# Redistributing the threshold-search rounds and overlapping the phase boundaries of a raw-semaphore gated-MLP kernel

A Trainium2 kernel in raw Bass, reviewed for correctness before it was run.

## The reference

~~~python
import numpy as np
import jax
import jax.numpy as jnp
def _softmax(x, axis=-1):
    return jax.nn.softmax(x, axis=axis)
def _gelu(x):
    return jax.nn.gelu(x, approximate=True)
def _silu(x):
    return jax.nn.silu(x)
def _sigmoid(x):
    return jax.nn.sigmoid(x)
def _layernorm(x, axis=-1, eps=1e-05):
    m = jnp.mean(x, axis=axis, keepdims=True)
    v = jnp.var(x, axis=axis, keepdims=True)
    return (x - m) / jnp.sqrt(v + eps)
def _scatter_add(tgt, idx, src, axis=0):
    return tgt.at[idx].add(src)
def _segment_sum(src, seg, n):
    return jax.ops.segment_sum(src, seg, n)
kernel_name = 'mk_recurrent_d1_jaxref_r4_dbd21a'
def setup_inputs(seed: int=0):
    np.random.seed(seed)
    _w = jnp.asarray
    def _L0_attn_setup():
        import jax, jax.numpy as jnp
        import numpy as np
        K_FACTOR = 0.5
        key = jax.random.key(seed)
        k1, k2, k3, k4 = jax.random.split(key, 4)
        B, S, H, I = (1, 512, 1024, 2752)
        x = jax.random.normal(k1, (B, S, H), dtype=jnp.float32)
        w_gate = jax.random.normal(k2, (I, H), dtype=jnp.float32) * 0.02
        w_up = jax.random.normal(k3, (I, H), dtype=jnp.float32) * 0.02
        w_down = jax.random.normal(k4, (H, I), dtype=jnp.float32) * 0.02
        return {'x': x, 'w_gate': w_gate, 'w_up': w_up, 'w_down': w_down}
    _L0_attn_in = _L0_attn_setup()
    def _L0_ffn_setup():
        import jax, jax.numpy as jnp
        import numpy as np
        D = 1024
        F = 2752
        B, S = (4, 512)
        key = jax.random.key(seed)
        k_x, k_g, k_u, k_d = jax.random.split(key, 4)
        scale = 0.02
        return {'x': jax.random.normal(k_x, (B, S, D), dtype=jnp.float32), 'W_gate': jax.random.normal(k_g, (F, D), dtype=jnp.float32) * scale, 'W_up': jax.random.normal(k_u, (F, D), dtype=jnp.float32) * scale, 'W_down': jax.random.normal(k_d, (D, F), dtype=jnp.float32) * scale}
    _L0_ffn_in = _L0_ffn_setup()
    _d = {'L0_attn_x': _L0_attn_in['x'], 'L0_attn_w_gate': _L0_attn_in['w_gate'], 'L0_attn_w_up': _L0_attn_in['w_up'], 'L0_attn_w_down': _L0_attn_in['w_down'], 'L0_ffn_W_gate': _L0_ffn_in['W_gate'], 'L0_ffn_W_up': _L0_ffn_in['W_up'], 'L0_ffn_W_down': _L0_ffn_in['W_down']}
    _x0 = _d['L0_attn_x']
    _d['L0_attn_x'] = jax.random.normal(jax.random.fold_in(jax.random.key(seed), 1), (4, 512, 1024), dtype=_x0.dtype)
    del _x0
    return _d
def reference(L0_attn_x, L0_attn_w_gate, L0_attn_w_up, L0_attn_w_down, L0_ffn_W_gate, L0_ffn_W_up, L0_ffn_W_down):
    def _L0_attn_ref(x, w_gate, w_up, w_down):
        import jax, jax.numpy as jnp
        import numpy as np
        K_FACTOR = 0.5
        s = jax.nn.silu(jnp.einsum('bsh,ih->bsi', x, w_gate))
        B, S, I = s.shape
        k = int(K_FACTOR * I)
        _, idx = jax.lax.top_k(-jnp.abs(s), k)
        flat = s.reshape(B * S, I)
        rows = jnp.arange(B * S)[:, None]
        flat = flat.at[rows, idx.reshape(B * S, k)].set(0.0)
        s = flat.reshape(B, S, I)
        s = s * jnp.einsum('bsh,ih->bsi', x, w_up)
        return jnp.einsum('bsi,hi->bsh', s, w_down)
    def _L0_ffn_ref(x, W_gate, W_up, W_down):
        import jax, jax.numpy as jnp
        import numpy as np
        D = 1024
        F = 2752
        B, S = (4, 512)
        out_shape = x.shape[:-1] + (W_down.shape[0],)
        xt = x.reshape(-1, x.shape[-1])
        up = xt @ W_up.T
        gate = jax.nn.silu(xt @ W_gate.T)
        y = gate * up @ W_down.T
        return y.reshape(out_shape)
    x = L0_attn_x
    xn = _layernorm(x, axis=-1)
    s = _L0_attn_ref(xn, L0_attn_w_gate, L0_attn_w_up, L0_attn_w_down)
    g = _silu(_L0_ffn_ref(xn, L0_ffn_W_gate, L0_ffn_W_up, L0_ffn_W_down))
    x = x + s * g
    return x
_drawn_inputs = setup_inputs
def setup_inputs(seed=0):
    import zlib
    import numpy as np
    out = dict(_drawn_inputs(seed))
    spreads = {}
    factors = {}
    for name, (base, spread) in spreads.items():
        noise = np.random.default_rng([zlib.crc32(name.encode()), seed]).standard_normal(out[name].shape)
        drawn = base * np.exp(spread * noise) if base else spread * noise
        out[name] = jnp.asarray(drawn.astype(out[name].dtype))
    for name, factor in factors.items():
        out[name] = (out[name] * factor).astype(out[name].dtype)
    return out
~~~

## The kernel before

This version passed the check below.

~~~python
from contextlib import ExitStack
import concourse.bass as bass
from concourse import mybir
F32 = mybir.dt.float32
F32R = mybir.dt.float32r
U32 = mybir.dt.uint32
I16 = mybir.dt.int16
BF16 = mybir.dt.bfloat16
ALU = mybir.AluOpType
ACT = mybir.ActivationFunctionType
P = 128
TOKENS = 2048
H = 1024
I = 2752
K_ZERO = int(0.5 * I)
EPS = 1e-5
TB = 512
NB = TOKENS // TB
NT = TB // P
KC = H // P
SLAB = 344
NS = I // SLAB
NJ = -(-I // P)
IP = NJ * P
RING = 4
AHEAD = RING - 1
A_TILES = NS * KC
B_TILES = 2 * NJ
TILES = A_TILES + B_TILES + 2 * NJ
B0 = A_TILES
BD0 = B0 + B_TILES
AD0 = BD0 + NJ
ROUNDS = 31
BITS_B = NJ
BITS_D = ROUNDS - BITS_B
DVE_ROWS = 2
ACT_ROWS = NT - DVE_ROWS
LOOP4 = NJ // 4 - 1
assert NS * SLAB == I and A_TILES % RING == 0 and B0 % RING == 0 and BD0 % RING == 0
assert AD0 % RING == 2 and TILES % RING == 0 and NJ == 4 * LOOP4 + 6 and 2 * BITS_D < NJ
assert I % 2 == 0 and TOKENS % TB == 0
def build(nc, x, w_a, w_b, wd_b, wd_a, out):
    x_v = x.rearrange("(b t p) h -> b p t h", t=NT, p=P)
    out_v = out.rearrange("(b t p) h -> b p t h", t=NT, p=P)
    base = -(-nc.sbuf_base // 64) * 64
    names = iter(range(100))
    with ExitStack() as ctx:
        place = [base]
        def at(name, words_shape, dt, offset):
            return nc.alloc_sbuf_tensor_at(name, [P, *words_shape], dt, offset=offset)
        def take(nbytes):
            got = place[0]
            place[0] += -(-nbytes // 32) * 32
            assert place[0] <= nc.sbuf_usable_end, place[0]
            return got
        def sem(name):
            return ctx.enter_context(nc.semaphore(name))
        xn_at = take(2 * KC * TB * 4)
        xnT = at("xnT", [2, KC, TB], F32R, xn_at)
        hid_ring = at("hid_ring", [RING, 2, TB], F32R, xn_at)
        key_buf = at("key_buf", [NJ * TB], F32, take(NJ * TB * 4))
        keys = key_buf[:, 0:NT * I].rearrange("p (t i) -> p t i", t=NT)
        key_bits = keys.bitcast(U32)
        hid_a = key_buf[:, :].rearrange("p (j n) -> p j n", j=NJ)
        prods = at("prods", [NT, IP], F32, take(NT * IP * 4))
        hid_buf = at("hid_buf", [NJ * TB], F32, take(NJ * TB * 4))
        hid_b = hid_buf[:, :].rearrange("p (j n) -> p j n", j=NJ)
        silu_g = hid_buf[:, 0:NT * H].rearrange("p (t h) -> p t h", t=NT)
        x_res = hid_buf[:, NT * H:2 * NT * H].rearrange("p (t h) -> p t h", t=NT)
        ring_at = take(RING * 2 * H * 4)
        w_hi = [at(f"w_hi{q}", [H], F32R, ring_at + q * 8 * H) for q in range(RING)]
        w_lo = [at(f"w_lo{q}", [H], F32R, ring_at + q * 8 * H + 4 * H) for q in range(RING)]
        w_raw = [at(f"w_raw{q}", [H], F32, ring_at + q * 8 * H + 4 * H) for q in range(RING)]
        ranks = at("ranks", [I], I16, take(2 * I))
        signs = at("signs", [I], BF16, take(2 * I))
        ident = at("ident", [P], F32, take(4 * P))
        def small(name, shape, dt=F32):
            n = 4
            for s in shape:
                n *= s
            return at(name, shape, dt, take(n))
        stats = small("stats", [NT, 2, 6])
        mean_var = small("mean_var", [NT, 2])
        var = small("var", [NT])
        rstd = small("rstd", [NT])
        newton = small("newton", [NT])
        found = small("found", [NT], U32)
        bit = small("bit", [NT], U32)
        cand = small("cand", [NT], U32)
        accept = small("accept", [NT], U32)
        ones = small("ones", [NT], U32)
        counts = small("counts", [NT])
        limits = small("limits", [NT])
        sign_sum = small("sign_sum", [NT])
        need2 = small("need2", [1])
        found_f = found[:, :].bitcast(F32)
        cand_f = cand[:, :].bitcast(F32)
        ps = ctx.enter_context(nc.psum_tensor("ps", [P, 8, TB], F32))
        landed = [sem(f"landed{q}") for q in range(RING)]
        tiles_done = sem("tiles_done")
        hi_ready = sem("hi_ready")
        lo_ready = sem("lo_ready")
        x_landed = sem("x_landed")
        xres_landed = sem("xres_landed")
        ln_step = sem("ln_step")
        xn_normed = sem("xn_normed")
        xn_turned = sem("xn_turned")
        xn_hi = sem("xn_hi")
        xn_ready = sem("xn_ready")
        a_mm = sem("a_mm")
        a_silu = sem("a_silu")
        a_prod = sem("a_prod")
        a_free = sem("a_free")
        b_silu = sem("b_silu")
        b_free = sem("b_free")
        hid_hi = sem("hid_hi")
        hid_lo = sem("hid_lo")
        bd_mm = sem("bd_mm")
        g_ready = sem("g_ready")
        turned = sem("turned")
        ha_even = sem("ha_even")
        ha_odd = sem("ha_odd")
        ad_mm = sem("ad_mm")
        ad_free = sem("ad_free")
        out_ready = sem("out_ready")
        stored = sem("stored")
        sel_init = sem("sel_init")
        sel_step = sem("sel_step")
        cand_ready = sem("cand_ready")
        act_counted = sem("act_counted")
        chk_step = sem("chk_step")
        found_ready = sem("found_ready")
        signed = sem("signed")
        signs_used = sem("signs_used")
        tie_step = sem("tie_step")
        masked = sem("masked")
        ident_ready = sem("ident_ready")
        consts = sem("consts")
        hid_used = tiles_done
        block = ctx.enter_context(nc.Block())
        @block.sync
        def _(sp):
            sp.sem_inc(tiles_done, RING)
            sp.dma_start(prods[:, :, 0:H], x_v[0]).then_inc(x_landed, 16)
            def load(q, first, n, src):
                if not first:
                    sp.wait_ge(tiles_done, n + 1)
                width = src.shape[-1]
                sp.dma_start(w_raw[q][:, 0:width], src).then_inc(landed[q], 16)
            with sp.Fori(0, NB) as b:
                with sp.Fori(0, A_TILES // RING) as i:
                    for q in range(RING):
                        load(q, False, b * TILES + i * RING + q, w_a[bass.ds(i * RING + q, 1)].rearrange("o p n -> (o p) n"))
                with sp.Fori(0, B_TILES // RING) as i:
                    for q in range(RING):
                        load(q, False, b * TILES + (B0 + q) + i * RING, w_b[bass.ds(i * RING + q, 1)].rearrange("o p n -> (o p) n"))
                with sp.Fori(0, NJ // RING) as i:
                    for q in range(RING):
                        load(q, False, b * TILES + (BD0 + q) + i * RING, wd_b[bass.ds(i * RING + q, 1)].rearrange("o p n -> (o p) n"))
                for j in range(NJ // RING * RING, NJ):
                    load(j % RING, False, b * TILES + (BD0 + j), wd_b[j])
                for j in range(6):
                    load((AD0 + j) % RING, False, b * TILES + (AD0 + j), wd_a[j])
                sp.wait_ge(tiles_done, b * TILES + (AD0 + 2 + RING))
                sp.dma_start(x_res, x_v[bass.ds(b, 1)].rearrange("o p t h -> (o p) t h")).then_inc(xres_landed, 16)
                sp.dma_start(prods[:, :, 0:H], x_v[bass.ds((b + 1) % NB, 1)].rearrange("o p t h -> (o p) t h")).then_inc(x_landed, 16)
                with sp.Fori(0, (NJ - 6) // RING) as i:
                    for q in range(RING):
                        load(q, False, b * TILES + (AD0 + 6 + q) + i * RING, wd_a[bass.ds(i * RING + (6 + q), 1)].rearrange("o p n -> (o p) n"))
            for q in range(AHEAD):
                load(q, False, NB * TILES + q, w_a[q])
        @block.tensor
        def _(pe):
            def weights(n):
                pe.wait_ge(lo_ready, n + 1)
            def down(b, m, j, q, hid_n, mm):
                weights(b * TILES + m)
                pe.wait_ge(hid_lo, hid_n + 1)
                s = q[1]
                q = q[0]
                last = j == NJ - 1
                for t in range(NT):
                    hi = hid_ring[:, s, 0, t * P:(t + 1) * P]
                    lo = hid_ring[:, s, 1, t * P:(t + 1) * P]
                    for half in range(2):
                        pe.matmul(ps[:, 2 * t + half, :], hi, w_hi[q][:, half * TB:(half + 1) * TB],
                                  start=(j == 0), stop=False)
                    for half in range(2):
                        pe.matmul(ps[:, 2 * t + half, :], hi, w_lo[q][:, half * TB:(half + 1) * TB],
                                  start=False, stop=False)
                    for half in range(2):
                        ins = pe.matmul(ps[:, 2 * t + half, :], lo, w_hi[q][:, half * TB:(half + 1) * TB],
                                        start=False, stop=last)
                    if last and t < NT - 1:
                        ins.then_inc(mm, 1)
                ins.then_inc(tiles_done, 1)
            pe.wait_ge(ident_ready, 2)
            with pe.Fori(0, NB) as b:
                pe.wait_ge(xn_normed, b * NT + NT)
                for k in range(KC):
                    pe.wait_ge(ad_free, b * NT + (k // 2 + 1))
                    for t in range(NT):
                        ins = pe.transpose(ps[:, k, t * P:(t + 1) * P], prods[:, t, k * P:(k + 1) * P], ident[:, :])
                    ins.then_inc(xn_turned, 1)
                with pe.Fori(0, NS) as s:
                    for k in range(KC):
                        q = k % RING
                        weights(b * TILES + s * KC + k)
                        for t in range(NT):
                            if k == 0:
                                pe.wait_ge(a_free, b * (NS * NT) + s * NT + (t + 1))
                                pe.wait_ge(xn_ready, b * KC + (2 * t + 2))
                            hi = xnT[:, 0, k, t * P:(t + 1) * P]
                            lo = xnT[:, 1, k, t * P:(t + 1) * P]
                            gate, up = slice(0, SLAB), slice(SLAB, 2 * SLAB)
                            first, last = k == 0, k == KC - 1
                            pe.matmul(ps[:, 2 * t, 0:SLAB], hi, w_hi[q][:, gate], start=first, stop=False)
                            pe.matmul(ps[:, 2 * t, 0:SLAB], hi, w_lo[q][:, gate], start=False, stop=False)
                            pe.matmul(ps[:, 2 * t + 1, 0:SLAB], hi, w_hi[q][:, up], start=first, stop=False)
                            pe.matmul(ps[:, 2 * t + 1, 0:SLAB], hi, w_lo[q][:, up], start=False, stop=False)
                            pe.matmul(ps[:, 2 * t, 0:SLAB], lo, w_hi[q][:, gate], start=False, stop=last)
                            ins = pe.matmul(ps[:, 2 * t + 1, 0:SLAB], lo, w_hi[q][:, up], start=False, stop=last)
                            if last and t < NT - 1:
                                ins.then_inc(a_mm, 1)
                        ins.then_inc(tiles_done, 1)
                with pe.Fori(0, NJ // 2) as i:
                    for c in range(2):
                        pe.wait_ge(b_free, b * NJ + i * 2 + (c + 1))
                        pe.wait_ge(a_free, b * (NS * NT) + (NS * NT + c + 1))
                        for u in range(2):
                            q = 2 * c + u
                            weights(b * TILES + i * RING + (B0 + q))
                            for k in range(KC):
                                hi = w_hi[q][:, k * P:(k + 1) * P]
                                lo = w_lo[q][:, k * P:(k + 1) * P]
                                pe.matmul(ps[:, q, :], hi, xnT[:, 0, k, :], start=(k == 0), stop=False)
                                pe.matmul(ps[:, q, :], hi, xnT[:, 1, k, :], start=False, stop=False)
                                ins = pe.matmul(ps[:, q, :], lo, xnT[:, 0, k, :], start=False, stop=(k == KC - 1))
                            ins.then_inc(tiles_done, 1)
                pe.wait_ge(b_free, b * NJ + (NJ + 2))
                pe.wait_ge(a_free, b * (NS * NT) + (NS * NT + NT))
                for j in range(RING):
                    down(b, BD0 + j, j, (j % RING, j % RING), b * (2 * NJ) + j, bd_mm)
                with pe.Fori(1, LOOP4) as i:
                    for r in range(RING):
                        down(b, i * RING + (BD0 + r), None, (r, r), b * (2 * NJ) + i * RING + r, bd_mm)
                for j in range(LOOP4 * RING, NJ):
                    down(b, BD0 + j, j, (j % RING, j % RING), b * (2 * NJ) + j, bd_mm)
                pe.wait_ge(masked, b * NT + NT)
                for j in range(NJ):
                    if j < 8:
                        pe.wait_ge(g_ready, b * NT + (j // 2 + 1))
                    else:
                        pe.wait_ge((ha_even, ha_odd)[j % 2], b * (NJ // 2) + (j - 8) // 2 + 1)
                    for t in range(NT):
                        ins = pe.transpose(ps[:, j % 8, t * P:(t + 1) * P], prods[:, t, j * P:(j + 1) * P], ident[:, :])
                    ins.then_inc(turned, 1)
                pe.wait_ge(ha_even, b * (NJ // 2) + NJ // 2)
                pe.wait_ge(ha_odd, b * (NJ // 2) + NJ // 2)
                for j in range(RING):
                    down(b, AD0 + j, j, ((j + 2) % RING, j % RING), b * (2 * NJ) + (NJ + j), ad_mm)
                with pe.Fori(1, LOOP4) as i:
                    for r in range(RING):
                        down(b, i * RING + (AD0 + r), None, ((r + 2) % RING, r), b * (2 * NJ) + i * RING + (NJ + r), ad_mm)
                for j in range(LOOP4 * RING, NJ):
                    down(b, AD0 + j, j, ((j + 2) % RING, j % RING), b * (2 * NJ) + (NJ + j), ad_mm)
        @block.scalar
        def _(act):
            def hi(q, turn, width):
                act.wait_ge(landed[q], turn * 16 + 16)
                act.activation(w_hi[q][:, 0:width], w_raw[q][:, 0:width], ACT.Copy).then_inc(hi_ready, 1)
            def hid_split(dst, src):
                act.activation(hid_ring[:, dst, 0, :], src, ACT.Copy).then_inc(hid_hi, 1)
            def count(n, extra):
                act.wait_ge(cand_ready, n + extra + 1)
                for t in range(DVE_ROWS, NT):
                    if t > DVE_ROWS:
                        act.wait_ge(act_counted, n * ACT_ROWS + (t - DVE_ROWS))
                    act.activation(signs[:, :], keys[:, t, :], ACT.Sign, bias=cand_f[:, t:t + 1], scale=-1.0,
                                   accum_out=counts[:, t:t + 1]).then_inc(act_counted, 1)
            act.wait_ge(consts, 1)
            act.activation(need2[:, :], need2[:, :], ACT.Silu)
            for q in range(AHEAD):
                hi(q, 0, 2 * SLAB)
            with act.Fori(0, NB) as b:
                turn = b * (TILES // RING)
                for k in range(KC):
                    act.wait_ge(xn_turned, b * KC + (k + 1))
                    act.activation(xnT[:, 0, k, :], ps[:, k, :], ACT.Copy).then_inc(xn_hi, 1)
                def silu_a(s, t):
                    if t < NT - 1:
                        act.wait_ge(a_mm, b * (NS * (NT - 1)) + s * (NT - 1) + (t + 1))
                    else:
                        act.wait_ge(tiles_done, b * TILES + s * KC + (KC + RING))
                    act.activation(keys[:, t, bass.ds(s * SLAB, SLAB)], ps[:, 2 * t, 0:SLAB], ACT.Silu).then_inc(a_silu, 1)
                with act.Fori(0, NS - 1) as s:
                    for k in range(AHEAD, KC + AHEAD):
                        hi(k % RING, turn + s * (KC // RING) + k // RING, 2 * SLAB)
                    for t in range(NT):
                        silu_a(s, t)
                for k in range(AHEAD, KC + AHEAD):
                    hi(k % RING, turn + ((NS - 1) * KC + k) // RING, 2 * SLAB if k < KC else H)
                for t in range(NT):
                    silu_a(NS - 1, t)
                act.wait_ge(stored, b * 16 + 16)
                with act.Fori(0, NJ // 2) as i:
                    for c in range(2):
                        m = B0 + 2 * c
                        hi((m + 3) % RING, turn + i + (m + 3) // RING, H)
                        act.wait_ge(tiles_done, b * TILES + i * RING + (m + 1 + RING))
                        act.activation(hid_b[:, bass.ds(i * 2 + c, 1), :].rearrange("p o n -> p (o n)"), ps[:, 2 * c, :], ACT.Silu).then_inc(b_silu, 1)
                        hi((m + 4) % RING, turn + i + (m + 4) // RING, H)
                        count(b * ROUNDS + i * 2 + c, b)
                act.wait_ge(hid_used, b * TILES + (BD0 + RING))
                for j in range(AHEAD):
                    act.wait_ge(b_free, b * NJ + (NJ + 2))
                    hid_split(j, hid_b[:, j, :])
                with act.Fori(0, LOOP4) as i:
                    for r in range(RING):
                        hi((r + 3) % RING, turn + i + (BD0 + r + 3) // RING, H)
                        act.wait_ge(hid_used, b * TILES + i * RING + (BD0 + r + RING))
                        hid_split((r + 3) % RING, hid_b[:, bass.ds(i * RING + (r + 3), 1), :].rearrange("p o n -> p (o n)"))
                        if r % 2 == 0:
                            count(b * ROUNDS + i * 2 + (BITS_B + r // 2), b)
                for j in range(LOOP4 * RING, NJ):
                    hi((j + 3) % RING, turn + (BD0 + j + 3) // RING, H)
                    if j + AHEAD < NJ:
                        act.wait_ge(hid_used, b * TILES + (BD0 + j + RING))
                        hid_split((j + 3) % RING, hid_b[:, j + AHEAD, :])
                    if j == LOOP4 * RING:
                        count(b * ROUNDS + (ROUNDS - 1), b)
                    if j >= LOOP4 * RING + 1 and j - LOOP4 * RING - 1 < NT:
                        t = j - LOOP4 * RING - 1
                        if t == 0:
                            act.wait_ge(found_ready, b + 1)
                        act.wait_ge(signs_used, b * NT + (t + 1))
                        act.activation(signs[:, :], keys[:, t, :], ACT.Sign, bias=found_f[:, t:t + 1], scale=-1.0,
                                       accum_out=sign_sum[:, t:t + 1]).then_inc(signed, 1)
                for t in range(NT):
                    if t < NT - 1:
                        act.wait_ge(bd_mm, b * (NT - 1) + (t + 1))
                    else:
                        act.wait_ge(tiles_done, b * TILES + (AD0 + RING))
                    act.activation(silu_g[:, t, :], ps[:, 2 * t:2 * t + 2, :], ACT.Silu).then_inc(g_ready, 1)
                for j in range(1, NJ, 2):
                    act.wait_ge(turned, b * NJ + (j + 1))
                    act.activation(hid_a[:, j, :], ps[:, j % 8, :], ACT.Copy).then_inc(ha_odd, 1)
                act.wait_ge(ha_even, b * (NJ // 2) + NJ // 2)
                act.wait_ge(ha_odd, b * (NJ // 2) + NJ // 2)
                for j in range(AHEAD):
                    hid_split(j, hid_a[:, j, :])
                with act.Fori(0, LOOP4) as i:
                    for r in range(RING):
                        hi((AD0 + r + 3) % RING, turn + i + (AD0 + r + 3) // RING, H)
                        act.wait_ge(hid_used, b * TILES + i * RING + (AD0 + r + RING))
                        hid_split((r + 3) % RING, hid_a[:, bass.ds(i * RING + (r + 3), 1), :].rearrange("p o n -> p (o n)"))
                for j in range(LOOP4 * RING, NJ):
                    hi((AD0 + j + 3) % RING, turn + (AD0 + j + 3) // RING, H if j + AHEAD < NJ else 2 * SLAB)
                    if j + AHEAD < NJ:
                        act.wait_ge(hid_used, b * TILES + (AD0 + j + RING))
                        hid_split((j + 3) % RING, hid_a[:, j + AHEAD, :])
        @block.gpsimd
        def _(pool):
            pool.memset(ident[:, :], 0.0).then_inc(ident_ready, 1)
            pool.wait_ge(ident_ready, 1)
            pool.affine_select(out=ident[:, :], in_=ident[:, :], compare_op=ALU.not_equal, fill=1.0, base=0,
                               pattern=[[-1, P]], channel_multiplier=1).then_inc(ident_ready, 1)
            def lo(q, n, width):
                pool.wait_ge(hi_ready, n + 1)
                pool.tensor_tensor(w_lo[q][:, 0:width], w_raw[q][:, 0:width], w_hi[q][:, 0:width].bitcast(F32),
                                   ALU.subtract).then_inc(lo_ready, 1)
            pool.dma_start(x_res[:, 0, 0:8], x_v[0][:, 0, 0:8]).then_inc(stored, 16)
            for q in range(AHEAD):
                lo(q, q, 2 * SLAB)
            with pool.Fori(0, NB) as b:
                lo(AHEAD, b * TILES + AHEAD, 2 * SLAB)
                with pool.Fori(1, A_TILES // RING) as i:
                    for q in range(RING):
                        lo(q, b * TILES + i * RING + q, 2 * SLAB)
                with pool.Fori(B0 // RING, TILES // RING) as i:
                    for q in range(RING):
                        lo(q, b * TILES + i * RING + q, H)
                for q in range(AHEAD):
                    lo(q, b * TILES + (TILES + q), 2 * SLAB)
                pool.wait_ge(xres_landed, b * 16 + 16)
                for t in range(NT):
                    pool.wait_ge(ad_free, b * NT + (NT + t + 1))
                    pool.tensor_tensor(x_res[:, t, :], x_res[:, t, :], silu_g[:, t, :], ALU.add).then_inc(out_ready, 1)
                pool.wait_ge(out_ready, b * NT + NT)
                pool.dma_start(out_v[bass.ds(b, 1)].rearrange("o p t h -> (o p) t h"), x_res).then_inc(stored, 16)
            pool.wait_ge(stored, 16 * NB + 16)
        @block.vector
        def _(dve):
            dve.memset(need2[:, :], 0.0).then_inc(consts, 1)
            dve.memset(ones[:, :], 1)
            dve.memset(limits[:, 0:DVE_ROWS], K_ZERO - 0.5)
            dve.memset(limits[:, DVE_ROWS:NT], 2 * K_ZERO - I - 0.5)
            dve.memset(prods[:, :, I:IP], 0.0).then_inc(consts, 1)
            dve.sem_inc(a_free, NT)
            dve.sem_inc(b_free, 2)
            dve.sem_inc(ad_free, NT)
            dve.sem_inc(signs_used, 1)
            dve.wait_ge(consts, 2)
            NORM_STEPS = 4 + 9
            def norm(n):
                done = [0]
                def step(ins):
                    done[0] += 1
                    ins.then_inc(ln_step, 1)
                    dve.wait_ge(ln_step, n * NORM_STEPS + done[0])
                dve.wait_ge(x_landed, n * 16 + 16)
                for t in range(NT):
                    for h in range(2):
                        ins = dve.bn_stats(stats[:, t, h, :], prods[:, t, h * TB:(h + 1) * TB])
                step(ins)
                dve.memset(var[:, :], EPS)
                for t in range(NT):
                    ins = dve.bn_aggr(mean_var[:, t, :], stats[:, t, :, :])
                step(ins)
                step(dve.tensor_tensor(var[:, :], mean_var[:, :, 1], var[:, :], ALU.add))
                step(dve.tensor_scalar(rstd[:, :].bitcast(U32), var[:, :].bitcast(U32), -0.5, float(0x5F3759DF), ALU.mult, ALU.add))
                for _ in range(3):
                    step(dve.scalar_tensor_tensor(out=newton[:, :], in0=rstd[:, :], scalar=-0.5, in1=var[:, :], op0=ALU.mult, op1=ALU.mult))
                    step(dve.tensor_tensor(newton[:, :], newton[:, :], rstd[:, :], ALU.mult))
                    step(dve.scalar_tensor_tensor(out=rstd[:, :], in0=newton[:, :], scalar=1.5, in1=rstd[:, :], op0=ALU.add, op1=ALU.mult))
                assert done[0] == NORM_STEPS
                for t in range(NT):
                    dve.tensor_scalar(prods[:, t, 0:H], prods[:, t, 0:H], mean_var[:, t, 0:1], rstd[:, t:t + 1],
                                      ALU.subtract, ALU.mult).then_inc(xn_normed, 1)
            ROUND_STEPS = DVE_ROWS + 3
            def search_round(n):
                for t in range(DVE_ROWS):
                    if t > 0:
                        dve.wait_ge(sel_step, n * ROUND_STEPS + t)
                    dve.tensor_scalar(ranks[:, :], keys[:, t, :], cand_f[:, t:t + 1], 0.0, ALU.is_lt, ALU.add,
                                      accum_out=counts[:, t:t + 1]).then_inc(sel_step, 1)
                base = n * ROUND_STEPS
                dve.wait_ge(sel_step, base + DVE_ROWS)
                dve.wait_ge(act_counted, n * ACT_ROWS + ACT_ROWS)
                dve.tensor_tensor(accept[:, :], counts[:, :], limits[:, :], ALU.is_le).then_inc(sel_step, 1)
                dve.wait_ge(sel_step, base + (DVE_ROWS + 1))
                dve.tensor_scalar(bit[:, :], bit[:, :], 1, None, ALU.logical_shift_right).then_inc(sel_step, 1)
                dve.copy_predicated(found[:, :], accept[:, :], cand[:, :]).then_inc(sel_step, 1)
                dve.wait_ge(sel_step, base + ROUND_STEPS)
                dve.tensor_tensor(cand[:, :], found[:, :], bit[:, :], ALU.bitwise_or).then_inc(cand_ready, 1)
            def hid_lo_part(s, src, n):
                dve.wait_ge(hid_hi, n + 1)
                dve.tensor_tensor(hid_ring[:, s, 1, :], src, hid_ring[:, s, 0, :].bitcast(F32), ALU.subtract).then_inc(hid_lo, 1)
            norm(0)
            with dve.Fori(0, NB) as b:
                for k in range(KC):
                    dve.wait_ge(xn_hi, b * KC + (k + 1))
                    dve.tensor_tensor(xnT[:, 1, k, :], ps[:, k, :], xnT[:, 0, k, :].bitcast(F32), ALU.subtract).then_inc(xn_ready, 1)
                with dve.Fori(0, NS) as s:
                    for t in range(NT):
                        n = b * (NS * NT) + s * NT + t
                        dve.wait_ge(a_silu, n + 1)
                        cols = bass.ds(s * SLAB, SLAB)
                        dve.tensor_tensor(prods[:, t, cols], ps[:, 2 * t + 1, 0:SLAB], keys[:, t, cols], ALU.mult).then_inc(a_free, 1)
                        dve.tensor_scalar(key_bits[:, t, cols], key_bits[:, t, cols], 0x7FFFFFFF, None, ALU.bitwise_and).then_inc(a_prod, 1)
                dve.memset(found[:, :], 0).then_inc(sel_init, 1)
                dve.memset(bit[:, :], 1 << (ROUNDS - 1)).then_inc(sel_init, 1)
                dve.wait_ge(sel_init, b * 2 + 2)
                dve.wait_ge(a_prod, b * (NS * NT) + NS * NT)
                dve.tensor_copy(cand[:, :], bit[:, :]).then_inc(cand_ready, 1)
                with dve.Fori(0, NJ // 2) as i:
                    for c in range(2):
                        dve.wait_ge(cand_ready, b * (ROUNDS + 1) + i * 2 + (c + 1))
                        search_round(b * ROUNDS + i * 2 + c)
                        dve.wait_ge(b_silu, b * NJ + i * 2 + (c + 1))
                        dve.wait_ge(tiles_done, b * TILES + i * RING + (B0 + 2 * c + 2 + RING))
                        chunk = hid_b[:, bass.ds(i * 2 + c, 1), :].rearrange("p o n -> p (o n)")
                        dve.tensor_tensor(chunk, ps[:, 2 * c + 1, :], chunk, ALU.mult).then_inc(b_free, 1)
                for j in range(AHEAD):
                    if j == 0:
                        dve.wait_ge(b_free, b * NJ + (NJ + 2))
                    hid_lo_part(j, hid_b[:, j, :], b * (2 * NJ) + j)
                with dve.Fori(0, LOOP4) as i:
                    for r in range(RING):
                        hid_lo_part((r + 3) % RING, hid_b[:, bass.ds(i * RING + (r + 3), 1), :].rearrange("p o n -> p (o n)"),
                                    b * (2 * NJ) + i * RING + (r + 3))
                        if r % 2 == 0:
                            dve.wait_ge(cand_ready, b * (ROUNDS + 1) + i * 2 + (BITS_B + r // 2 + 1))
                            search_round(b * ROUNDS + i * 2 + (BITS_B + r // 2))
                CHECK_STEPS = ACT_ROWS + 2
                def check_found():
                    dve.tensor_tensor(cand[:, :], found[:, :], ones[:, :], ALU.add).then_inc(chk_step, 1)
                    dve.wait_ge(chk_step, b * CHECK_STEPS + 1)
                    for t in range(DVE_ROWS, NT):
                        dve.tensor_scalar(ranks[:, :], keys[:, t, :], cand_f[:, t:t + 1], 0.0, ALU.is_lt, ALU.add,
                                          accum_out=counts[:, t:t + 1]).then_inc(chk_step, 1)
                        dve.wait_ge(chk_step, b * CHECK_STEPS + (t - DVE_ROWS + 2))
                    dve.tensor_scalar(accept[:, DVE_ROWS:NT], counts[:, DVE_ROWS:NT], K_ZERO - 0.5, None, ALU.is_le).then_inc(chk_step, 1)
                    dve.wait_ge(chk_step, b * CHECK_STEPS + CHECK_STEPS)
                    dve.memset(bit[:, :], 0)
                    dve.copy_predicated(found[:, DVE_ROWS:NT], accept[:, DVE_ROWS:NT], cand[:, DVE_ROWS:NT]).then_inc(found_ready, 1)
                def mask(t):
                    base = b * (5 * NT) + 5 * t
                    if t > 0:
                        dve.wait_ge(masked, b * NT + t)
                    dve.wait_ge(signed, b * NT + (t + 1))
                    dve.tensor_scalar(ranks[:, :], signs[:, :], 0.0, None, ALU.is_equal).then_inc(tie_step, 1)
                    dve.wait_ge(tie_step, base + 1)
                    dve.tensor_tensor_scan(ranks[:, :], ranks[:, :], ranks[:, :], 0.0, ALU.add, ALU.add).then_inc(tie_step, 1)
                    dve.wait_ge(tie_step, base + 2)
                    dve.scalar_tensor_tensor(out=need2[:, :], in0=ranks[:, I - 1:I], scalar=0.5, in1=sign_sum[:, t:t + 1],
                                             op0=ALU.mult, op1=ALU.subtract).then_inc(tie_step, 1)
                    dve.wait_ge(tie_step, base + 3)
                    if 2 * K_ZERO != I:
                        raise NotImplementedError("another share of zeros")
                    dve.tensor_scalar(ranks[:, :], ranks[:, :], need2[:, :], None, ALU.is_gt).then_inc(tie_step, 1)
                    dve.wait_ge(tie_step, base + 4)
                    dve.tensor_tensor(ranks[:, :], ranks[:, :], signs[:, :], ALU.is_gt).then_inc(tie_step, 1)
                    dve.wait_ge(tie_step, base + 5)
                    dve.sem_inc(signs_used, 1)
                    dve.tensor_tensor(prods[:, t, 0:I], prods[:, t, 0:I], ranks[:, :], ALU.mult).then_inc(masked, 1)
                for j in range(LOOP4 * RING, NJ):
                    if j + AHEAD < NJ:
                        hid_lo_part((j + 3) % RING, hid_b[:, j + AHEAD, :], b * (2 * NJ) + (j + AHEAD))
                    if j == LOOP4 * RING:
                        dve.wait_ge(cand_ready, b * (ROUNDS + 1) + ROUNDS)
                        search_round(b * ROUNDS + (ROUNDS - 1))
                        dve.wait_ge(cand_ready, b * (ROUNDS + 1) + (ROUNDS + 1))
                        dve.memset(accept[:, :], 0)
                        check_found()
                    elif j - LOOP4 * RING - 1 < NT:
                        mask(j - LOOP4 * RING - 1)
                dve.wait_ge(masked, b * NT + NT)
                for j in range(0, NJ, 2):
                    dve.wait_ge(turned, b * NJ + (j + 1))
                    dve.tensor_copy(hid_a[:, j, :], ps[:, j % 8, :]).then_inc(ha_even, 1)
                for j in range(AHEAD):
                    hid_lo_part(j, hid_a[:, j, :], b * (2 * NJ) + (NJ + j))
                with dve.Fori(0, LOOP4) as i:
                    for r in range(RING):
                        hid_lo_part((r + 3) % RING, hid_a[:, bass.ds(i * RING + (r + 3), 1), :].rearrange("p o n -> p (o n)"),
                                    b * (2 * NJ) + i * RING + (NJ + r + 3))
                for j in range(LOOP4 * RING, NJ - AHEAD):
                    hid_lo_part((j + 3) % RING, hid_a[:, j + AHEAD, :], b * (2 * NJ) + (NJ + j + AHEAD))
                norm(b + 1)
                for t in range(NT):
                    if t < NT - 1:
                        dve.wait_ge(ad_mm, b * (NT - 1) + (t + 1))
                    else:
                        dve.wait_ge(tiles_done, b * TILES + (TILES + RING))
                    dve.wait_ge(g_ready, b * NT + (t + 1))
                    dve.tensor_tensor(silu_g[:, t, :], ps[:, 2 * t:2 * t + 2, :], silu_g[:, t, :], ALU.mult).then_inc(ad_free, 1)
def kernel(L0_attn_x, L0_attn_w_gate, L0_attn_w_up, L0_attn_w_down, L0_ffn_W_gate, L0_ffn_W_up, L0_ffn_W_down):
    import numpy as np
    import concourse.bacc as bacc
    from concourse.bass_utils import run_bass_kernel_spmd
    def padded(w, rows):
        full = np.zeros((rows, w.shape[1]), w.dtype)
        full[:w.shape[0]] = w
        return full
    x = np.ascontiguousarray(np.asarray(L0_attn_x).reshape(TOKENS, H))
    parts = [np.asarray(w).reshape(NS, SLAB, KC, P).transpose(0, 2, 3, 1) for w in (L0_attn_w_gate, L0_attn_w_up)]
    w_a = np.ascontiguousarray(np.concatenate(parts, axis=3)).reshape(A_TILES, P, 2 * SLAB)
    parts = [padded(np.asarray(w), IP).reshape(NJ, P, KC, P).transpose(0, 3, 2, 1) for w in (L0_ffn_W_gate, L0_ffn_W_up)]
    w_b = np.ascontiguousarray(np.stack(parts, axis=1)).reshape(B_TILES, P, H)
    wd_b = padded(np.ascontiguousarray(np.asarray(L0_ffn_W_down).T), IP).reshape(NJ, P, H)
    wd_a = padded(np.ascontiguousarray(np.asarray(L0_attn_w_down).T), IP).reshape(NJ, P, H)
    arrays = {"x": x, "w_a": w_a, "w_b": w_b, "wd_b": wd_b, "wd_a": wd_a}
    nc = bacc.Bacc("TRN2", target_bir_lowering=False, num_devices=1)
    args = [nc.dram_tensor(name, a.shape, mybir.dt.from_np(a.dtype), kind="ExternalInput").ap() for name, a in arrays.items()]
    out = nc.dram_tensor("out", (TOKENS, H), F32, kind="ExternalOutput").ap()
    build(nc, *args, out)
    r = run_bass_kernel_spmd(nc, [arrays], core_ids=[0])
    return r.results[0]["out"].reshape(L0_attn_x.shape)
~~~

## The change

The change shortens the stalls between phases of each 512-token block. It moves five more search rounds into the FFN up/gate phase, three per trip for the first five trips, so that the down-projection phase holds four rounds and spaced-out masking. The first tile of each down projection visits its PSUM banks in the order in which they come free and waits per bank. The scalar and vector engines prepare the first three hidden chunks of the attention down projection while the remaining transposes are still being evacuated.

~~~diff
--- before.py
+++ after.py
@@ -30,15 +30,18 @@
 B0 = A_TILES
 BD0 = B0 + B_TILES
 AD0 = BD0 + NJ
 ROUNDS = 31
-BITS_B = NJ
+THREES = 5
+BITS_B = NJ + THREES
 BITS_D = ROUNDS - BITS_B
 DVE_ROWS = 2
 ACT_ROWS = NT - DVE_ROWS
 LOOP4 = NJ // 4 - 1
+EARLY = 9
+SEARCH4 = BITS_D // 2
 assert NS * SLAB == I and A_TILES % RING == 0 and B0 % RING == 0 and BD0 % RING == 0
-assert AD0 % RING == 2 and TILES % RING == 0 and NJ == 4 * LOOP4 + 6 and 2 * BITS_D < NJ
+assert AD0 % RING == 2 and TILES % RING == 0 and NJ == 4 * LOOP4 + 6 and 2 * SEARCH4 == BITS_D and 4 * SEARCH4 + 1 + 2 * NT < NJ
 assert I % 2 == 0 and TOKENS % TB == 0
 def build(nc, x, w_a, w_b, wd_b, wd_a, out):
     x_v = x.rearrange("(b t p) h -> b p t h", t=NT, p=P)
     out_v = out.rearrange("(b t p) h -> b p t h", t=NT, p=P)
@@ -172,15 +175,17 @@
         @block.tensor
         def _(pe):
             def weights(n):
                 pe.wait_ge(lo_ready, n + 1)
-            def down(b, m, j, q, hid_n, mm):
+            def down(b, m, j, q, hid_n, mm, order=range(NT), bank_free=None):
                 weights(b * TILES + m)
                 pe.wait_ge(hid_lo, hid_n + 1)
                 s = q[1]
                 q = q[0]
                 last = j == NJ - 1
-                for t in range(NT):
+                for t in order:
+                    for semaphore, value in bank_free(t) if bank_free else ():
+                        pe.wait_ge(semaphore, value)
                     hi = hid_ring[:, s, 0, t * P:(t + 1) * P]
                     lo = hid_ring[:, s, 1, t * P:(t + 1) * P]
                     for half in range(2):
                         pe.matmul(ps[:, 2 * t + half, :], hi, w_hi[q][:, half * TB:(half + 1) * TB],
@@ -236,11 +241,14 @@
                                 pe.matmul(ps[:, q, :], hi, xnT[:, 0, k, :], start=(k == 0), stop=False)
                                 pe.matmul(ps[:, q, :], hi, xnT[:, 1, k, :], start=False, stop=False)
                                 ins = pe.matmul(ps[:, q, :], lo, xnT[:, 0, k, :], start=False, stop=(k == KC - 1))
                             ins.then_inc(tiles_done, 1)
-                pe.wait_ge(b_free, b * NJ + (NJ + 2))
-                pe.wait_ge(a_free, b * (NS * NT) + (NS * NT + NT))
-                for j in range(RING):
+                def after_b(t):
+                    if t < 2:
+                        return [(b_free, b * NJ + (NJ + t + 1))]
+                    return [(a_free, b * (NS * NT) + (NS * NT + t + 1))]
+                down(b, BD0, 0, (0, 0), b * (2 * NJ), bd_mm, order=(2, 3, 0, 1), bank_free=after_b)
+                for j in range(1, RING):
                     down(b, BD0 + j, j, (j % RING, j % RING), b * (2 * NJ) + j, bd_mm)
                 with pe.Fori(1, LOOP4) as i:
                     for r in range(RING):
                         down(b, i * RING + (BD0 + r), None, (r, r), b * (2 * NJ) + i * RING + r, bd_mm)
@@ -254,11 +262,13 @@
                         pe.wait_ge((ha_even, ha_odd)[j % 2], b * (NJ // 2) + (j - 8) // 2 + 1)
                     for t in range(NT):
                         ins = pe.transpose(ps[:, j % 8, t * P:(t + 1) * P], prods[:, t, j * P:(j + 1) * P], ident[:, :])
                     ins.then_inc(turned, 1)
-                pe.wait_ge(ha_even, b * (NJ // 2) + NJ // 2)
-                pe.wait_ge(ha_odd, b * (NJ // 2) + NJ // 2)
-                for j in range(RING):
+                def after_turn(t):
+                    turns = (NJ - 1 - 2 * t) // 8 * 4 + t + 1
+                    return [(ha_even, b * (NJ // 2) + turns), (ha_odd, b * (NJ // 2) + turns)]
+                down(b, AD0, 0, (2, 0), b * (2 * NJ) + NJ, ad_mm, order=(3, 0, 1, 2), bank_free=after_turn)
+                for j in range(1, RING):
                     down(b, AD0 + j, j, ((j + 2) % RING, j % RING), b * (2 * NJ) + (NJ + j), ad_mm)
                 with pe.Fori(1, LOOP4) as i:
                     for r in range(RING):
                         down(b, i * RING + (AD0 + r), None, ((r + 2) % RING, r), b * (2 * NJ) + i * RING + (NJ + r), ad_mm)
@@ -294,44 +304,51 @@
                         act.wait_ge(tiles_done, b * TILES + s * KC + (KC + RING))
                     act.activation(keys[:, t, bass.ds(s * SLAB, SLAB)], ps[:, 2 * t, 0:SLAB], ACT.Silu).then_inc(a_silu, 1)
                 with act.Fori(0, NS - 1) as s:
                     for k in range(AHEAD, KC + AHEAD):
+                        if k == KC + AHEAD - 1:
+                            for t in range(NT):
+                                silu_a(s, t)
                         hi(k % RING, turn + s * (KC // RING) + k // RING, 2 * SLAB)
-                    for t in range(NT):
-                        silu_a(s, t)
                 for k in range(AHEAD, KC + AHEAD):
+                    if k == KC + AHEAD - 1:
+                        for t in range(NT):
+                            silu_a(NS - 1, t)
                     hi(k % RING, turn + ((NS - 1) * KC + k) // RING, 2 * SLAB if k < KC else H)
-                for t in range(NT):
-                    silu_a(NS - 1, t)
                 act.wait_ge(stored, b * 16 + 16)
-                with act.Fori(0, NJ // 2) as i:
-                    for c in range(2):
-                        m = B0 + 2 * c
-                        hi((m + 3) % RING, turn + i + (m + 3) // RING, H)
-                        act.wait_ge(tiles_done, b * TILES + i * RING + (m + 1 + RING))
-                        act.activation(hid_b[:, bass.ds(i * 2 + c, 1), :].rearrange("p o n -> p (o n)"), ps[:, 2 * c, :], ACT.Silu).then_inc(b_silu, 1)
-                        hi((m + 4) % RING, turn + i + (m + 4) // RING, H)
-                        count(b * ROUNDS + i * 2 + c, b)
+                for first, end, rounds in ((0, THREES, 3), (THREES, NJ // 2, 2)):
+                    with act.Fori(first, end) as i:
+                        n = b * ROUNDS + i * rounds + first * (3 - rounds)
+                        for c in range(2):
+                            m = B0 + 2 * c
+                            hi((m + 3) % RING, turn + i + (m + 3) // RING, H)
+                            act.wait_ge(tiles_done, b * TILES + i * RING + (m + 1 + RING))
+                            act.activation(hid_b[:, bass.ds(i * 2 + c, 1), :].rearrange("p o n -> p (o n)"), ps[:, 2 * c, :],
+                                           ACT.Silu).then_inc(b_silu, 1)
+                            count(n + c, b)
+                            hi((m + 4) % RING, turn + i + (m + 4) // RING, H)
+                        if rounds == 3:
+                            count(n + 2, b)
                 act.wait_ge(hid_used, b * TILES + (BD0 + RING))
                 for j in range(AHEAD):
-                    act.wait_ge(b_free, b * NJ + (NJ + 2))
+                    act.wait_ge(b_free, b * NJ + (j + 3))
                     hid_split(j, hid_b[:, j, :])
-                with act.Fori(0, LOOP4) as i:
+                with act.Fori(0, SEARCH4) as i:
                     for r in range(RING):
                         hi((r + 3) % RING, turn + i + (BD0 + r + 3) // RING, H)
                         act.wait_ge(hid_used, b * TILES + i * RING + (BD0 + r + RING))
+                        if r == 0:
+                            act.wait_ge(b_free, b * NJ + (NJ + 2))
                         hid_split((r + 3) % RING, hid_b[:, bass.ds(i * RING + (r + 3), 1), :].rearrange("p o n -> p (o n)"))
                         if r % 2 == 0:
                             count(b * ROUNDS + i * 2 + (BITS_B + r // 2), b)
-                for j in range(LOOP4 * RING, NJ):
+                for j in range(SEARCH4 * RING, NJ):
                     hi((j + 3) % RING, turn + (BD0 + j + 3) // RING, H)
                     if j + AHEAD < NJ:
                         act.wait_ge(hid_used, b * TILES + (BD0 + j + RING))
                         hid_split((j + 3) % RING, hid_b[:, j + AHEAD, :])
-                    if j == LOOP4 * RING:
-                        count(b * ROUNDS + (ROUNDS - 1), b)
-                    if j >= LOOP4 * RING + 1 and j - LOOP4 * RING - 1 < NT:
-                        t = j - LOOP4 * RING - 1
+                    t = (j - SEARCH4 * RING - 1) // 2
+                    if j % 2 == 1 and t < NT:
                         if t == 0:
                             act.wait_ge(found_ready, b + 1)
                         act.wait_ge(signs_used, b * NT + (t + 1))
                         act.activation(signs[:, :], keys[:, t, :], ACT.Sign, bias=found_f[:, t:t + 1], scale=-1.0,
@@ -344,12 +361,14 @@
                     act.activation(silu_g[:, t, :], ps[:, 2 * t:2 * t + 2, :], ACT.Silu).then_inc(g_ready, 1)
                 for j in range(1, NJ, 2):
                     act.wait_ge(turned, b * NJ + (j + 1))
                     act.activation(hid_a[:, j, :], ps[:, j % 8, :], ACT.Copy).then_inc(ha_odd, 1)
+                    c = (j - EARLY) // 4
+                    if j >= EARLY and (j - EARLY) % 4 == 0 and c < AHEAD:
+                        act.wait_ge((ha_even, ha_odd)[c % 2], b * (NJ // 2) + (c // 2 + 1))
+                        hid_split(c, hid_a[:, c, :])
                 act.wait_ge(ha_even, b * (NJ // 2) + NJ // 2)
                 act.wait_ge(ha_odd, b * (NJ // 2) + NJ // 2)
-                for j in range(AHEAD):
-                    hid_split(j, hid_a[:, j, :])
                 with act.Fori(0, LOOP4) as i:
                     for r in range(RING):
                         hi((AD0 + r + 3) % RING, turn + i + (AD0 + r + 3) // RING, H)
                         act.wait_ge(hid_used, b * TILES + i * RING + (AD0 + r + RING))
@@ -462,21 +481,23 @@
                 dve.memset(bit[:, :], 1 << (ROUNDS - 1)).then_inc(sel_init, 1)
                 dve.wait_ge(sel_init, b * 2 + 2)
                 dve.wait_ge(a_prod, b * (NS * NT) + NS * NT)
                 dve.tensor_copy(cand[:, :], bit[:, :]).then_inc(cand_ready, 1)
-                with dve.Fori(0, NJ // 2) as i:
+                for first, end, rounds in ((0, THREES, 3), (THREES, NJ // 2, 2)):
+                  with dve.Fori(first, end) as i:
+                    n = i * rounds + first * (3 - rounds)
                     for c in range(2):
-                        dve.wait_ge(cand_ready, b * (ROUNDS + 1) + i * 2 + (c + 1))
-                        search_round(b * ROUNDS + i * 2 + c)
+                        for r in range(c, c + 1 if c == 0 else rounds):
+                            dve.wait_ge(cand_ready, b * (ROUNDS + 1) + n + (r + 1))
+                            search_round(b * ROUNDS + n + r)
                         dve.wait_ge(b_silu, b * NJ + i * 2 + (c + 1))
                         dve.wait_ge(tiles_done, b * TILES + i * RING + (B0 + 2 * c + 2 + RING))
                         chunk = hid_b[:, bass.ds(i * 2 + c, 1), :].rearrange("p o n -> p (o n)")
                         dve.tensor_tensor(chunk, ps[:, 2 * c + 1, :], chunk, ALU.mult).then_inc(b_free, 1)
+                dve.wait_ge(b_free, b * NJ + (NJ + 2))
                 for j in range(AHEAD):
-                    if j == 0:
-                        dve.wait_ge(b_free, b * NJ + (NJ + 2))
                     hid_lo_part(j, hid_b[:, j, :], b * (2 * NJ) + j)
-                with dve.Fori(0, LOOP4) as i:
+                with dve.Fori(0, SEARCH4) as i:
                     for r in range(RING):
                         hid_lo_part((r + 3) % RING, hid_b[:, bass.ds(i * RING + (r + 3), 1), :].rearrange("p o n -> p (o n)"),
                                     b * (2 * NJ) + i * RING + (r + 3))
                         if r % 2 == 0:
@@ -513,25 +534,24 @@
                     dve.tensor_tensor(ranks[:, :], ranks[:, :], signs[:, :], ALU.is_gt).then_inc(tie_step, 1)
                     dve.wait_ge(tie_step, base + 5)
                     dve.sem_inc(signs_used, 1)
                     dve.tensor_tensor(prods[:, t, 0:I], prods[:, t, 0:I], ranks[:, :], ALU.mult).then_inc(masked, 1)
-                for j in range(LOOP4 * RING, NJ):
+                for j in range(SEARCH4 * RING, NJ):
                     if j + AHEAD < NJ:
                         hid_lo_part((j + 3) % RING, hid_b[:, j + AHEAD, :], b * (2 * NJ) + (j + AHEAD))
-                    if j == LOOP4 * RING:
-                        dve.wait_ge(cand_ready, b * (ROUNDS + 1) + ROUNDS)
-                        search_round(b * ROUNDS + (ROUNDS - 1))
+                    if j == SEARCH4 * RING:
                         dve.wait_ge(cand_ready, b * (ROUNDS + 1) + (ROUNDS + 1))
                         dve.memset(accept[:, :], 0)
                         check_found()
-                    elif j - LOOP4 * RING - 1 < NT:
-                        mask(j - LOOP4 * RING - 1)
+                    elif j % 2 == 1 and (j - SEARCH4 * RING - 1) // 2 < NT:
+                        mask((j - SEARCH4 * RING - 1) // 2)
                 dve.wait_ge(masked, b * NT + NT)
                 for j in range(0, NJ, 2):
                     dve.wait_ge(turned, b * NJ + (j + 1))
                     dve.tensor_copy(hid_a[:, j, :], ps[:, j % 8, :]).then_inc(ha_even, 1)
-                for j in range(AHEAD):
-                    hid_lo_part(j, hid_a[:, j, :], b * (2 * NJ) + (NJ + j))
+                    c = (j - EARLY - 1) // 4
+                    if j > EARLY and (j - EARLY - 1) % 4 == 0 and c < AHEAD:
+                        hid_lo_part(c, hid_a[:, c, :], b * (2 * NJ) + (NJ + c))
                 with dve.Fori(0, LOOP4) as i:
                     for r in range(RING):
                         hid_lo_part((r + 3) % RING, hid_a[:, bass.ds(i * RING + (r + 3), 1), :].rearrange("p o n -> p (o n)"),
                                     b * (2 * NJ) + i * RING + (NJ + r + 3))
~~~

## The check

The check is the build for the chip, then a run in the instruction-level simulator with its race detector on. The run must end, and the outputs must be finite and agree with the reference within bounds. The ways it can end:

A. it passes
B. a data race: two accesses to the same memory (SBUF, PSUM or DRAM) that nothing orders, a PSUM bank conflict among them
C. a semaphore race: a wait that different increments can meet, or an increment or clear that is not ordered with a wait and can change what the wait sees
D. deadlock or hang: instructions wait on each other for ever, whether the build finds the cycle, the simulator stops, or the run times out
E. NaN or inf turns up in an output or on the way
F. wrong values: finite, but they differ from the reference by more than the check allows
G. a read of memory that was never written or still holds another tile's data, or an access out of bounds
H. the build refuses the kernel: no space, an operand or instruction that the hardware rules do not allow, or a check of the builder such as low-precision accumulation
I. the chip stops the program with an error

## The review, before the run

Constants: NJ=22, B0=64, BD0=108, AD0=130, TILES=152, BITS_B=27, BITS_D=4, SEARCH4=2, LOOP4=4. The asserts hold; the new one gives 4·2+1+8=17<22.

**Search rounds.** ACT and DVE both use `first * (3 - rounds)`. Trips 0–4 cover rounds 0–14. Trips 5–10 start at 2·5+5=15 and end at 26. The two SEARCH4 trips cover rounds 27–30. That makes 31 rounds, and `cand_ready` rises by 32 per block, matching `b * (ROUNDS + 1)`. `range(c, c + 1 if c == 0 else rounds)` runs round n before chunk 0, and n+1 (and n+2) before chunk 1. ACT counts in the same order. Each next round waits on `cand_ready`, which also orders reuse of `counts`, `signs` and `ranks`.

**Deadlock in the B phase.** `count(n + c, b)` now precedes `hi((m + 4) % RING…)`. PE needs that tile only in the next trip. The count needs only the previous round, and DVE finishes that round before waiting on PE for its multiply. `count(n + 2)` comes after every `hi` of its trip. DVE's chunk-1 multiply waits for tile B0+4i+3, whose `hi` opens the same trip. No cycle.

**A phase.** `silu_a` moves ahead of the `hi` for k=10. It waits for tile 8s+7, whose weights are already split, while k=10 is tile 8s+10. No cycle. The order of `hi` tiles is unchanged, so the pool's `hi_ready` counts still match.

**First FFN down tile.** t=2,3 use banks 4–7, last read in the A phase. They wait for `a_free` at 35 and 36 (initial 4 plus 31 and 32). t=0,1 use banks 0–3 and wait for `b_free` at 23 and 24 (initial 2 plus 21 and 22). These are exactly the last readers. `mm` increments only on the last tile, which keeps the default order.

**Early `hid_split` in the FFN down phase.** `b_free >= j+3` means multiply j is done. The `xnT` alias is protected by `hid_used >= BD0 + RING`, meaning all 108 A and B tiles are finished. Later chunks are covered by the full `b_free` wait at r==0.

**Down-phase unrolling.** ACT and DVE both handle `hid` chunks 3–10 in the loop and 11–21 after it, giving 22 `hid_hi` and 22 `hid_lo`. Masks fall at j=9, 11, 13, 15 on both engines. `check_found` at j=8 precedes ACT's `found_ready` wait. In each odd step ACT issues `hid_split` before the sign pass, and DVE does `hid_lo_part` before `mask`, so neither blocks the other.

**Attention down projection, the least trusted place.** `after_turn` gives 9, 10, 11, 8 for t=0..3. The last transposes per bank pair are (16,17), (18,19), (20,21), (14,15). Their `ha_even`/`ha_odd` ordinals are 9, 10, 11, 8, so every bank is drained before the `start=True` matmul overwrites it. The skill's "PSUM — Partial Sum Buffer" says different engines collide per bank and quadrant. Here PE starts on banks 6–7 while readers are on banks 0–5.

Early splits run on ACT at j=9, 13, 17 and on DVE at j=10, 14, 18, each for c=0, 1, 2. ACT waits `ha_even>=1`, `ha_odd>=1`, `ha_even>=2`, which are the writes of chunks 0, 1, 2. Ring slots 0–2 were last read by FFN down tiles 20, 21, 18. ACT has already waited `tiles_done >= AD0 + RING` in the `silu_g` step. DVE at j=10 waits on ACT's j=9, which needs only `turned`≥10 and an earlier even copy. PE's transposes up to that `turned` count need only copies made before that wait. No cycle.

**Other aliases.** The `prods` and `x_res` reloads wait for tile AD0+1, after all transposes and all `hid_b` readers. `silu_g` still follows the last FFN matmuls.

**Build and numerics.** The mixed indentation in the DVE loop is legal Python. `Fori` with a nonzero start was already in use. No new operand forms, sizes or dtypes appear. Search and accumulation arithmetic are unchanged; only the bank visiting order differs.

Chances: A 0.91, B 0.03, C 0.01, D 0.02, E 0.00, F 0.01, G 0.01, H 0.01, I 0.00.

Forecast: A

## The result

The version passed the check.

## Which parts matter

Each of these was run through the same check:

- the change without its part at lines 258 to 322 (from `pe.wait_ge(ha_even, b * (NJ // 2) + NJ // 2)`) of the kernel before: deadlocked ("DeadlockException: Deadlock detected! / simulate(): machine quiescent with 7 timeline(s) still parked — deadlock: /   core 0 I-2716: parked on SemWait { wait: SyncWait { sync_type: semaphore, id: 105, ant_name: Some("hi_ready"), wait_mode: sem_ge_reg, wait_value: None, wait_reg: Some("Pool_tmp_2713") }, receive_overhead_ns: 35 }")
- the change without its part at lines 348 to 478 (from `act.wait_ge(ha_even, b * (NJ // 2) + NJ // 2)`) of the kernel before: deadlocked ("DeadlockException: Deadlock detected! / simulate(): machine quiescent with 43 timeline(s) still parked — deadlock: /   core 0 I-2215: parked on DeviceAcquire { device: Engine { engine: Activation, component: WAIT_STAGE }, role: OTHER, parts: DeviceParts { mask: 65535, mode: 0 } }")

## Why

**Search rounds, scalar against vector.** Both engines loop over `((0, THREES, 3), (THREES, NJ // 2, 2))`. Trips 0 to 4 hold rounds 0 to 14, and trips 5 to 10 hold rounds 15 to 26. The offset `first * (3 - rounds)` gives 2·5+5=15 at the join. The two `SEARCH4` trips add rounds 27 to 30, so there are 31 in all. Scalar's `count(n)` needs vector's round n-1, through `act.wait_ge(cand_ready, n + extra + 1)`. Vector's round n needs `count(n)`, through `act_counted`. With the same split on both sides, neither needs a hidden chunk that the other has yet to reach. The two runs with a part left out bear on this place.

**Run without lines 258 to 322.** Scalar goes back to two counts a trip while vector keeps three rounds. Counted in block 0:
- Vector, trip 1, c=1, does rounds 4 and 5 and then multiplies chunk 3.
- `count(5)` stands in scalar's trip 2, c=1, after its wait for tile B0+10.
- Tensor's trip 2, c=1, comes before that tile and waits for `b_free` of 6, which is the initial 2 plus chunks 0 to 3.

So vector waits for scalar, scalar for tensor, and tensor for vector. The printed Pool wait on `hi_ready` fits, since scalar splits no further tile.

**Run without lines 348 to 478.** Scalar keeps three counts a trip and vector goes back to two rounds. In block 0, scalar's `count(8)` ends its trip 2 and needs round 7. Round 7 is in vector's trip 3, c=1, after the multiply of chunk 6. That multiply waits on `b_silu`, and the Silu of chunk 6 is in scalar's trip 3, after `count(8)`. The two wait on each other. The printed Activation entry fits a blocked scalar engine but does not name the wait.

**First FFN down tile.** Order `(2, 3, 0, 1)` waits for `a_free` 35 and 36 and for `b_free` 23 and 24. These are the last vector reads of bank pairs 4–5, 6–7, 0–1 and 2–3. Scalar's reads precede them through `a_silu` and `b_silu`. All four are already met when tensor reaches them: `down` first waits for `hid_lo`, and vector makes that increment after its own wait for `b_free` of 24. By reading, a value one lower would therefore change nothing here (not run).

**First attention down tile.** `turns` is 9, 10, 11, 8 for t=0 to 3. The last transposes in those bank pairs are (16,17), (18,19), (20,21) and (14,15), whose copies have the same ordinals. Using 8 for every t would free three pairs too early (not run).

**Early splits.** Scalar writes ring slots 0 to 2 at j=9, 13 and 17. The FFN readers of those slots are finished, because the last `silu_g` step waits for `tiles_done` of `AD0 + RING`. The chunk itself is ordered by `act.wait_ge((ha_even, ha_odd)[c % 2], b * (NJ // 2) + (c // 2 + 1))`. Vector's low part follows through `hid_hi`. It stands at j=10, 14 and 18, after the scalar step it needs, and that step's own wait names copies of chunks 0 to 2. Scalar's order also puts it behind `turned` of 10, 14 or 18, whose transposes need vector copies that stand earlier in vector's order.

**Ring order.** Moving `silu_a` ahead of the split for k=10 keeps the order of `hi` tiles. It waits for tile 8s+7, while k=10 is tile 8s+10.

**Not settled.** By the counts above both runs stop in the FFN up/gate phase of block 0. They therefore do not show whether `after_turn`, scalar's early splits or the moved `silu_a`, each of which was in a left-out part, matter. `after_b`, vector's early low parts and the spaced masking were in neither part. These rest on the full pass and on reading.

## On a chip

The keys of the search come from `ACT.Silu`, and the Trainium skill's "ScalarE: Activation LUTs" says the tables are built to an error budget and are not fp32-exact; whether the simulator gives the same values, and so the same elements near the threshold, is not shown. No time on a chip is shown either, so the gain from the overlap is open.

## The review in hindsight

The forecast was right. What decided it was counting rounds on both engines ("That makes 31 rounds, and `cand_ready` rises by 32 per block") and then testing the interleaving: "DVE finishes that round before waiting on PE for its multiply". That second step holds because `count` needs only round n-1 and the two loops split the rounds alike. The two runs with a part left out break that agreement and deadlock.

The bank ordinals 9, 10, 11, 8 and the `a_free` and `b_free` values check out against the code.

One limit: the review gave least trust to the attention down projection and did not say that the scalar and vector loops are safe only as a pair. The runs expose that coupling and, by count, never reach the place it distrusted.

## What to carry to other kernels

When work is moved between trips of loops that run on several engines, totals are not enough. For each trip, list which round each engine needs before which chunk, and check that no engine needs a round which its partner places behind a later chunk, following the waits through a third engine such as tensor as well. By count, changing the number of rounds per trip on one engine alone deadlocks here in both directions; the two runs, whose left-out parts also held other changes, did deadlock. When one wait for all banks is split into a wait per bank, work out the ordinal of the last reader of each bank, since the Trainium skill's "PSUM — Partial Sum Buffer" has the first matmul of a group overwrite its output.
